# A change to a kernel

A Trainium2 kernel in raw Bass. Each change is traced through the code before it is run; then its result is given, and at the end why.

## The inputs

From the reference program:

~~~python
kernel_name = 'mk_prb_d1_jaxref_r4_4adf6a'
~~~

The reference program's inputs, by name, type and shape:

~~~text
L0_attn_x: float32 [1, 2048, 512]
L0_attn_x_q: float32 [1, 1, 512]
L0_attn_x_k: float32 [1, 1, 512]
L0_attn_x_v: float32 [1, 1, 512]
L0_attn_Wq: float32 [512, 512]
L0_attn_Wk: float32 [512, 512]
L0_attn_Wv: float32 [512, 512]
L0_attn_emb0: float32 [1, 1, 512]
L0_attn_emb1: float32 [1, 1, 512]
L0_ffn_Wr: float32 [64, 512]
L0_ffn_router_bias: float32 [64]
L0_ffn_affinity: float32 [64, 4]
L0_ffn_te_W1: float32 [256, 512]
L0_ffn_te_b1: float32 [256]
L0_ffn_te_W2: float32 [4, 256]
L0_ffn_te_b2: float32 [4]
L0_ffn_Wg: float32 [64, 512, 128]
L0_ffn_Wu: float32 [64, 512, 128]
L0_ffn_Wd: float32 [64, 128, 512]
L0_ffn_Sg: float32 [2, 512, 512]
L0_ffn_Su: float32 [2, 512, 512]
L0_ffn_Sd: float32 [2, 512, 512]
~~~

## The kernel

This version passes the check below. Parts that the changes do not touch are left out, as marked.

~~~python
from contextlib import ExitStack, contextmanager
import concourse.bass as bass
from concourse import mybir
ALU = mybir.AluOpType
ACT = mybir.ActivationFunctionType
AX_X = mybir.AxisListType.X
F32 = mybir.dt.float32
F32R = mybir.dt.float32r
BF16 = mybir.dt.bfloat16
F16 = mybir.dt.float16
I32 = mybir.dt.int32
U32 = mybir.dt.uint32
P = 128
N = 2048
D = 512
DC = D // P
NT = N // P
CH = 512
NCH = N // CH
TPC = CH // P
H = 8
DH = D // H
VW = DH + 1
E = 64
K = 4
F = 128
NS = 8
SLOTS = NT * NS
SCORES_FREE, PROBS_FREE, SUMS_FREE, ROWS_FREE = 2, 4, 2, 2
LIST_SHARE = [[5] * DC, [5] * DC, [8, 8, 8, 0]]
assert sum(map(sum, LIST_SHARE)) == K * NT
WCOLS = DC * 2 * F + D
EPS = 1e-5
THRESHOLD = 0.001
MASKED = -64.0
ND = 4
assert (K * N + E * (P - 1)) // P <= SLOTS <= P
ROW_E0, ROW_E1, ROW_AFF, ROW_RB, ROW_B2 = 0, D, 2 * D, 2 * D + ND * E, 2 * D + ND * E + E
ROW_COLS = ROW_B2 + ND
COL_XQ, COL_XK, COL_XV, COL_B1 = 0, DC, 2 * DC, 3 * DC
COL_COLS = COL_B1 + 2
def at_least(eng, sem, value):
    if not (isinstance(value, int) and value <= 0):
        eng.wait_ge(sem, value)
class Own:
    def __init__(self, eng, sem):
        self.eng, self.sem, self.base, self.n = eng, sem, 0, 0
    def mark(self, ins):
        ins.then_inc(self.sem, 1)
        self.n += 1
    def wait(self):
        self.eng.wait_ge(self.sem, self.base + self.n)
    def step(self, ins):
        self.mark(ins)
        self.wait()
    @contextmanager
    def loop(self, trips, per_trip, first=0):
        outer = self.base + self.n
        with self.eng.Fori(first, first + trips) as i:
            self.base, self.n = outer - first * per_trip + i * per_trip, 0
            yield i
            assert self.n == per_trip, self.n
        self.base, self.n = outer + trips * per_trip, 0
def list_share(m, n):
    share = [LIST_SHARE[m][j] for m in range(3) for j in range(DC)]
    first = sum(share[:m * DC + n])
    return range(first, first + share[m * DC + n])
def slot_steps(step, loop):
    for f in range(NS + 1):
        step(0, f, 0)
    with loop(NT - 2) as i:
        for f in range(1, NS + 1):
            step(i * NS, f, i)
    for f in range(1, NS):
        step((NT - 1) * NS, f, NT - 1)
def build(nc, x, wqkv, cols, rows, wr, te1, te2, wshared, wexperts, out):
    with ExitStack() as ctx:
        def sb(name, shape, dt=F32, phase=ctx):
            return phase.enter_context(nc.sbuf_tensor(name, shape, dt))
        def sem(name):
            return ctx.enter_context(nc.semaphore(name))
        xn_dram = nc.dram_tensor("xn_dram", [N, D], F32, kind="Internal").ap()
        part_dram = nc.dram_tensor("part_dram", [NT, P, D], F32, kind="Internal").ap()
        y_dram = nc.dram_tensor("y_dram", [SLOTS * P, D], F32, kind="Internal").ap()
        xT_dram = nc.dram_tensor("xT_dram", [NT, P, DC, P], F32, kind="Internal").ap()
        q_dram = nc.dram_tensor("q_dram", [D, N], BF16, kind="Internal").ap()
        k_dram = nc.dram_tensor("k_dram", [D, N], BF16, kind="Internal").ap()
        v_dram = nc.dram_tensor("v_dram", [H, P, NT, VW], F32, kind="Internal").ap()
# ... lines 89 to 97 left out
        before = sb("before", [P, P], BF16)
# ... lines 99 to 128 left out
        psum = ctx.enter_context(nc.psum_tensor("psum", [P, 8, CH], F32))
        with ExitStack() as front:
            reg_b = sb("reg_b", [P, NT * D], phase=front)
            reg_c = sb("reg_c", [P, 4608], phase=front)
            XW = N + 8
            xnT = sb("xnT", [P, DC, XW], phase=front)
            w_r = [sb(f"w_r{m}", [P, 2, DC, D], F32R, front) for m in range(3)]
            mix_r = [sb(f"mix_r{b}", [P, 2, DC, CH], F32R, front) for b in range(2)]
            mraw = [sb(f"mraw{b}", [P, DC, CH], phase=front) for b in range(2)]
            bits = [sb("qbits", [P, DC, CH], BF16, front), sb("kbits", [P, DC, CH], BF16, front)]
            vals = sb("vals", [P, H, TPC, VW], phase=front)
        with ExitStack() as early:
# ... lines 141 to 144 left out
            wk_raw = sb("wk_raw", [P, DC, D], phase=early)
        w_raw = [mraw[1], wk_raw, wv_raw]
        with ExitStack() as early:
            for name, shape, dt in (("reg_b__", [P, NT * D], F32), ("reg_c__", [P, 4608], F32), ("xnT__", [P, DC, XW], F32),
# ... lines 149 to 186 left out
            vraw = sb("vraw", [P, 2, NT, VW], phase=end)
            pf = sb("pf", [P, 4, 2, CH], phase=end)
            ph = sb("ph", [P, 4, 2, CH], F32R, end)
            pl = sb("pl", [P, 4, 2, CH], F32R, end)
            v_r = [sb(f"v_r{hh}", [P, 2, NT, VW], F32R, end) for hh in range(2)]
            osb = sb("osb", [VW, 2, CH], phase=end)
            xo = sb("xo", [P, TPC, DH], phase=end)
            rden = sb("rden", [P, TPC], phase=end)
            acc = sb("acc", [P, NT, D], phase=end)
            yrows = sb("yrows", [P, K, D], phase=end)
            ysum = sb("ysum", [P, 2, D], phase=end)
        def gate_up(w, c):
            return w[:, c * 2 * F:(c + 1) * 2 * F]
        def down(w):
            return w[:, DC * 2 * F:WCOLS]
        UP, DOWN, ALL = slice(0, DC * 2 * F), slice(DC * 2 * F, WCOLS), slice(0, WCOLS)
        def as_f32(ap):
            return ap.bitcast(F32)
        x_in = [sem(f"x_in{g}") for g in range(NCH)]
        rows_in, cols_in, te_in, wr_in = sem("rows_in"), sem("cols_in"), sem("te_in"), sem("wr_in")
        w_in = [sem(f"w_in{m}") for m in range(3)]
        dve_own, act_own, pool_own = sem("dve_own"), sem("act_own"), sem("pool_own")
        consts = sem("consts")
        var_eps, rstd_ok, xn_ok, xn_out = sem("var_eps"), sem("rstd_ok"), sem("xn_ok"), sem("xn_out")
        xT_ps, xT_ok, xm_ok = sem("xT_ps"), sem("xT_ok"), sem("xm_ok")
        lg_ps, h1_ps, h1_ok, h1b_ok, z_ps, z_ok, z_exp = (sem(n) for n in (
            "lg_ps", "h1_ps", "h1_ok", "h1b_ok", "z_ps", "z_ok", "z_exp"))
        lg_shift, lg_exp, onehot_ok, rank_ps, count_ps = (sem(n) for n in (
            "lg_shift", "lg_exp", "onehot_ok", "rank_ps", "count_ps"))
        pair_ok, list_ps, eid_ok, eid_ps, idx_ok, eidrow_ok, route_read = (sem(n) for n in (
            "pair_ok", "list_ps", "eid_ok", "eid_ps", "idx_ok", "eidrow_ok", "route_read"))
        qk_read = sem("qk_read")
        xx_ok = sem("xx_ok")
        mixed, mix_high, mix_low = sem("mixed"), sem("mix_high"), sem("mix_low")
        w_high, w_low = [sem(f"w_high{m}") for m in range(3)], [sem(f"w_low{m}") for m in range(3)]
        ones_ok, te2_in = sem("ones_ok"), sem("te2_in")
        scale_ok, v_scaled = sem("scale_ok"), [sem("v_scaled0"), sem("v_scaled1")]
        proj_ps, bits_read, v_read = sem("proj_ps"), sem("bits_read"), sem("v_read")
        sw_in = [sem(f"sw_in{b}") for b in range(2)]
        ew_in = [sem(f"ew_in{r}") for r in range(4)]
        xg_in = [sem(f"xg_in{r}") for r in range(4)]
        bits_ok, bits_out, v_out = sem("bits_ok"), sem("bits_out"), sem("v_out")
        xT_out, xtile_in, gt_ps = sem("xT_out"), sem("xtile_in"), sem("gt_ps")
        x_high, x_low, st_high, st_low = sem("x_high"), sem("x_low"), sem("st_high"), sem("st_low")
        eup_exp, eup_low, edn_high, edn_low = sem("eup_exp"), sem("eup_low"), sem("edn_high"), sem("edn_low")
        sw_high, sw_low = sem("sw_high"), sem("sw_low")
        gu_ps, silu_ok, h_ok, hT_ps, hT_high, hT_low = ([sem(f"{n}_moe"), sem(f"{n}_shared")] for n in (
            "gu_ps", "silu_ok", "h_ok", "hT_ps", "hT_high", "hT_low"))
        y_ps, y_ok, y_out = sem("y_ps"), sem("y_ok"), [sem("y_out0"), sem("y_out1")]
        sh_ps, part_ok, part_out, xt_in = sem("sh_ps"), sem("part_ok"), sem("part_out"), sem("xt_in")
        sh_read = sem("sh_read")
        head_in = [sem("head_in0"), sem("head_in1")]
        acc_in, combined = [sem(f"acc_in{c}") for c in range(NCH)], sem("combined")
        v_high, v_low = [sem("v_high0"), sem("v_high1")], [sem("v_low0"), sem("v_low1")]
        yrows_in, rows_added = sem("yrows_in"), sem("rows_added")
        s_ps, p_exp, p_low, pv_ps, oT_ok, o_ps, o_read, unit_ok, fin_out = (sem(n) for n in (
            "s_ps", "p_exp", "p_low", "pv_ps", "oT_ok", "o_ps", "o_read", "unit_ok", "fin_out"))
        block = ctx.enter_context(nc.Block())
        chunks = list(range(NCH))[::-1]
        units = [(hh, c) for hh in range(2) for c in chunks]
        pairs = [(v, p) for v, (_, c) in enumerate(units) for p in range(2 * (c + 1))]
        NU, NP = len(units), len(pairs)
        first_pair = [min(n for n, (w, _) in enumerate(pairs) if w == v) for v in range(NU)]
        def last_of(v):
            return first_pair[v] + 2 * (units[v][1] + 1)
        def later(steps, v):
            n = last_of(v) + steps
            return n % NP, n >= NP
        SUMS, BACK, ADD = 3, 3, 6
        AHEAD = 3
        ROW_STEPS = (12, 22, 31, 37)
        VALUES_STEPS = (34, 14)
        LEAD = ADD + 1
        def rounds(part, loop):
            part(0, 0, LEAD, None)
            with loop(H // 2 - 1) as m:
                part(m, LEAD, NP, None)
                part(m + 1, 0, LEAD, m)
            part(H // 2 - 1, LEAD, NP, None)
        def low_and_high(n):
            return n % 3 == 2
        def first_column(c, p):
            return CH // 2 if p == 2 * c + 1 else 0
        @block.sync
        def _(sp):
# ... lines 272 to 280 left out
            for m in range(1, 3):
                sp.dma_start(w_raw[m][:, :, :], wqkv[m]).then_inc(w_in[m], 16)
            sp.dma_start(rows_sb[:, :], rows.to_broadcast([P, ROW_COLS])).then_inc(rows_in, 16)
            xnv = xn_dram.rearrange("(t p) d -> p t d", p=P)
            for g in range(NCH):
                sp.wait_ge(xn_ok, (g + 1) * TPC)
                sp.dma_start(xnv[:, g * TPC:(g + 1) * TPC, :], xs[:, g * TPC:(g + 1) * TPC, :]).then_inc(xn_out, 16)
            sp.wait_ge(w_low[1], 1)
            sp.dma_start(te1_sb, te1).then_inc(te_in, 16)
            def load_expert(s, r):
                e = sp.value_load(eid_row[0:1, bass.ds(s, 1)], min_val=0, max_val=E - 1)
                sp.dma_start(eraw[:, r, :], wexperts[bass.ds(e, 1)].rearrange("a p n -> p (a n)")).then_inc(ew_in[r], 16)
            def load_shared(u):
                sp.dma_start(sraw[:, u % 2 * WCOLS:(u % 2 + 1) * WCOLS], wshared[u]).then_inc(sw_in[u % 2], 16)
            def store_bits(c):
                t = slice(c * CH, (c + 1) * CH)
                sp.wait_ge(bits_ok, (c + 1) * 2 * DC)
                for m, d in ((0, q_dram), (1, k_dram)):
                    sp.dma_start(d.rearrange("(c p) n -> p c n", p=P)[:, :, t], bits[m][:, :, :]).then_inc(bits_out, 16)
            def store_values(c):
                sp.wait_ge(v_read, (c + 1) * TPC)
                sp.wait_ge(ones_ok, 1)
                sp.dma_start(v_dram.rearrange("h p t v -> p h t v")[:, :, c * TPC:(c + 1) * TPC],
                             vals[:, :, :, :]).then_inc(v_out, 16)
            for t in range(NT):
                sp.wait_ge(xT_ok, t + 1)
                sp.dma_start(xT_dram[t], xnT[:, :, 1 + t * P:1 + (t + 1) * P]).then_inc(xT_out, 16)
            for c in range(NCH - 1):
                store_bits(c)
                store_values(c)
            sp.wait_ge(xT_out, 16 * NT)
            sp.wait_ge(eidrow_ok, 1)
            sp.wait_ge(route_read, 1)
            sp.wait_ge(mixed, 3 * NCH)
            for s in range(4):
                load_expert(s, s)
            for u in range(2):
                load_shared(u)
            sp.dma_start(xtile[:, :, :], xT_dram[0]).then_inc(xtile_in, 16)
            store_bits(NCH - 1)
            sp.wait_ge(proj_ps, NCH * 3 * DC)
            sp.dma_start(xt[:, :], x[0:P, :]).then_inc(xt_in, 16)
            def load_head(m, hh):
                h = m * 2 + hh
                for dst, d in ((queries, q_dram), (keys, k_dram)):
                    sp.dma_start(dst[:, hh, :], d.rearrange("(h r) n -> h r n", r=DH)[bass.ds(h, 1)].rearrange(
                        "a r n -> r (a n)")).then_inc(head_in[hh], 16)
                sp.dma_start(vraw[:, hh].rearrange("p t v -> p (t v)"), v_dram[bass.ds(h, 1)].rearrange(
                    "a p t v -> p (a t v)")).then_inc(head_in[hh], 16)
            def step(base, f, i):
                s = base + f
                if isinstance(s, int) and s + 2 < NS:
                    sp.wait_ge(sw_low, s + 1)
                    load_shared(s + 2)
                if isinstance(s, int) and s == 1:
                    store_values(NCH - 1)
                if f == 0:
                    return
                if isinstance(s, int) and s == SLOTS - 1:
                    sp.wait_ge(edn_low, SLOTS)
                    sp.wait_ge(eup_low, SLOTS)
                    sp.wait_ge(bits_out, 16 * 2 * NCH)
                    sp.wait_ge(v_out, 16 * NCH)
                    load_head(0, 0)
                    load_head(0, 1)
                sp.wait_ge(y_ok, s)
                sp.dma_start(y_slots[bass.ds(s - 1, 1)].rearrange("a p d -> p (a d)"), ysb[:, (f - 1) % 2, :]).then_inc(
                    y_out[(f - 1) % 2], 16)
                if not isinstance(s, int) or s + 3 < SLOTS:
                    sp.wait_ge(edn_low, s)
                    load_expert(s + 3, (f + 3) % 4)
                if f == 2 and not (isinstance(i, int) and i == NT - 1):
                    sp.wait_ge(st_low, i + 1)
                    sp.dma_start(xtile[:, :, :], xT_dram[bass.ds(i + 1, 1)].rearrange("a p c n -> p (a c) n")).then_inc(xtile_in, 16)
                if f == NS:
                    sp.wait_ge(part_ok, i + 1)
                    sp.dma_start(part_dram[bass.ds(i, 1)].rearrange("a p d -> p (a d)"), psh[:, :]).then_inc(part_out, 16)
                    sp.dma_start(xt[:, :], x[bass.ds((i + 1) * P, P), :]).then_inc(xt_in, 16)
# ... lines 359 to 369 left out
                             part_dram[c * TPC:(c + 1) * TPC].rearrange("t p d -> p t d")).then_inc(acc_in[c], 16)
            with sp.Fori(0, H // 2 - 1) as m:
                for hh in range(2):
                    sp.wait_ge(pv_ps, m * NP + (last_of(NCH * hh + NCH - 1) + PROBS_FREE))
                    load_head(m + 1, hh)
            ov = out.rearrange("(t p) d -> p t d", p=P)
            for heads, units_done in ((slice(0, (H - 1) * DH), H // 2 * NU - 2 * NCH), (slice((H - 1) * DH, D), H // 2 * NU - NCH)):
                for n, c in enumerate(chunks):
                    tiles = slice(c * TPC, (c + 1) * TPC)
                    sp.wait_ge(rows_added, (n + 1) * TPC + ROWS_FREE)
                    sp.wait_ge(unit_ok, units_done + n + 1)
                    sp.dma_start(ov[:, tiles, heads], acc[:, tiles, heads]).then_inc(fin_out, 16)
            sp.wait_ge(fin_out, 16 * 2 * NCH)
        @block.gpsimd
        def _(pool):
            own = Own(pool, pool_own)
            own.mark(pool.memset(ident[:, :], 0.0))
            own.mark(pool.memset(ones_b[:, :], 1.0))
            own.mark(pool.memset(before[:, :], 1.0))
            own.mark(pool.memset(mhalf[:, :], -0.5))
            own.mark(pool.memset(xnT[:, :, 0:1], 0.0))
            own.mark(pool.memset(ones_e[:, :], 1.0))
            own.mark(pool.iota(iota_e[:, :], [[1, E]], base=0, channel_multiplier=0, allow_small_or_imprecise_dtypes=True))
            own.mark(pool.iota(iota_s[:, :], [[1, P]], base=0, channel_multiplier=0, allow_small_or_imprecise_dtypes=True))
            own.mark(pool.iota(tok_i[:, :], [[P, NT]], base=0, channel_multiplier=1, allow_small_or_imprecise_dtypes=True))
            own.step(pool.iota(part_i[:, :], [[0, 1]], base=0, channel_multiplier=1, allow_small_or_imprecise_dtypes=True))
            own.step(pool.affine_select(out=ident[:, :], in_=ident[:, :], compare_op=ALU.not_equal, fill=1.0, base=0,
                                        pattern=[[-1, P]], channel_multiplier=1))
            own.step(pool.affine_select(out=before[:, :], in_=before[:, :], compare_op=ALU.is_gt, fill=0.0, base=0,
                                        pattern=[[1, P]], channel_multiplier=-1))
            pool.tensor_scalar(masked_b[:, :], ident[:, :], MASKED, None, ALU.mult).then_inc(consts, 1)
            def differences(c):
                pool.wait_ge(xT_ok, (c + 1) * TPC)
                at_least(pool, mixed, 3 * c)
                pool.tensor_tensor(xx, xnT[:, :, c * CH:c * CH + CH], xnT[:, :, c * CH + 1:c * CH + CH + 1],
                                   ALU.subtract).then_inc(xx_ok, 1)
            def weights_low(m):
                pool.wait_ge(w_high[m], 1)
                pool.tensor_tensor(w_r[m][:, 1], w_raw[m][:, :, :], as_f32(w_r[m][:, 0]), ALU.subtract).then_inc(w_low[m], 1)
            def input_low(g):
                pool.wait_ge(mix_high, g + 1)
                pool.tensor_tensor(mix_r[g % 2][:, 1], mraw[g % 2][:, :, :], as_f32(mix_r[g % 2][:, 0]),
                                   ALU.subtract).then_inc(mix_low, 1)
            def values_input(c):
                g = 3 * c + 2
                pool.wait_ge(xx_ok, c + 1)
                pool.wait_ge(mix_low, g - 1)
                own.step(pool.tensor_tensor(mraw[g % 2][:, :, :], xx, cols_sb[:, COL_XV:COL_XV + DC].unsqueeze(2).to_broadcast([P, DC, CH]),
                                            ALU.mult))
                pool.tensor_tensor(mraw[g % 2][:, :, :], mraw[g % 2][:, :, :], xnT[:, :, c * CH + 1:c * CH + CH + 1],
                                   ALU.add).then_inc(mixed, 1)
            for g in range(NCH):
                if g == NCH - 1:
                    differences(0)
                pool.wait_ge(var_eps, g + 1)
                t = slice(g * TPC, (g + 1) * TPC)
                pool.tensor_tensor(rstd[:, t], mv[:, t, 1], mhalf[:, :], ALU.pow).then_inc(rstd_ok, 1)
            weights_low(0)
            pool.wait_ge(cols_in, 16)
            for c in range(NCH):
                input_low(3 * c)
                if c == 0:
                    weights_low(1)
                input_low(3 * c + 1)
                values_input(c)
                if c == 0:
                    pool.wait_ge(h1_ps, 1)
                    pool.memset(vals[:, :, :, :].rearrange("p h t v -> p (h t) v")[:, :, DH:VW], 1.0).then_inc(ones_ok, 1)
                    pool.wait_ge(rows_in, 16)
                    pool.tensor_tensor(rows_sb[:, ROW_E1:ROW_E1 + D], rows_sb[:, ROW_E1:ROW_E1 + D],
                                       rows_sb[:, ROW_E0:ROW_E0 + D], ALU.subtract).then_inc(scale_ok, 1)
                input_low(3 * c + 2)
                if c + 1 < NCH:
                    differences(c + 1)
            def gather(s, r):
                own.step(pool.tensor_copy(idx_now[:, r:r + 1], idx[:, bass.ds(s, 1)]))
                pool.nop(nofuse=True)
                pool.indirect_dma_start(out=xg[:, r, :], out_offset=None, in_=xn_dram,
                                        in_offset=bass.IndirectOffsetOnAxis(ap=idx_now[:, r:r + 1], axis=0)).then_inc(
                    xg_in[r], 16)
            pool.wait_ge(xn_out, 16 * NCH)
            pool.wait_ge(idx_ok, 1)
            pool.wait_ge(route_read, 1)
            for s in range(4):
                gather(s, s)
            def step(base, f, i):
                s = base + f
                if f and (not isinstance(s, int) or s + 3 < SLOTS):
                    pool.wait_ge(gt_ps, s)
                    gather(s + 3, (f + 3) % 4)
            slot_steps(step, lambda n: own.loop(n, NS, 1))
            def scale_values(m, hh):
                pool.wait_ge(head_in[hh], m * 48 + 48)
                v = vraw[:, hh, :, 0:DH]
                pool.tensor_tensor(v, v, rows_sb[:, bass.ds(m * (2 * DH) + (ROW_E1 + hh * DH), DH)].unsqueeze(1).to_broadcast([P, NT, DH]),
                                   ALU.mult).then_inc(v_scaled[hh], 1)
            pool.wait_ge(scale_ok, 1)
            scale_values(0, 0)
            pool.wait_ge(y_out[0], 16 * SLOTS // 2)
            pool.wait_ge(y_out[1], 16 * SLOTS // 2)
            pool.wait_ge(part_out, 16 * NT)
            pool.wait_ge(sh_ps, SLOTS)
            pool.nop(nofuse=True).then_inc(combined, 1)
            def experts_sums(m, more):
                for q in range(TPC):
                    if q == 1:
                        scale_values(m, 1)
                    if q == 3 and more:
                        scale_values(m + 1, 0)
                    tile = m * -TPC + (NT - TPC + q)
                    own.step(pool.tensor_copy(idx_now[:, 0:K], sloti[:, bass.ds(tile, 1), :].rearrange("p t k -> p (t k)")))
                    pool.wait_ge(combined, m * TPC + (q + 1))
                    pool.nop(nofuse=True)
                    for k in range(K):
                        pool.indirect_dma_start(
                            out=yrows[:, k, :], out_offset=None, in_=y_dram,
                            in_offset=bass.IndirectOffsetOnAxis(ap=idx_now[:, k:k + 1], axis=0)).then_inc(yrows_in, 16)
                    pool.wait_ge(yrows_in, m * (16 * K * TPC) + 16 * K * (q + 1))
                    pool.wait_ge(rows_added, m * TPC + (q + 1))
                    w = wgt[:, :, bass.ds(tile, 1)].to_broadcast([P, K, D])
                    own.step(pool.tensor_tensor(yrows[:, :, :], yrows[:, :, :], w, ALU.mult))
                    own.step(pool.tensor_tensor(yrows[:, 0:2, :], yrows[:, 0:2, :], yrows[:, 2:4, :], ALU.add))
                    pool.tensor_tensor(ysum[:, q % 2], yrows[:, 0, :], yrows[:, 1, :], ALU.add).then_inc(combined, 1)
            with own.loop(H // 2 - 1, TPC * 3) as m:
                experts_sums(m, True)
            experts_sums(H // 2 - 1, False)
        @block.scalar
        def _(act):
            own = Own(act, act_own)
            def weights_high(m, d):
                act.wait_ge(w_in[m], 16)
                return act.activation(w_r[m][:, 0, d], w_raw[m][:, d], ACT.Copy)
            for t in range(NT):
                act.wait_ge(xT_ps, t + 1)
                act.activation(xnT[:, :, 1 + t * P:1 + (t + 1) * P], psum[:, t % 2, :].rearrange("p (c n) -> p c n", c=DC),
                               ACT.Copy).then_inc(xT_ok, 1)
                if t >= TPC:
                    m, d = divmod(t - TPC, DC)
                    ins = weights_high(m, d)
                    if d == DC - 1:
                        ins.then_inc(w_high[m], 1)
            def input_high(g):
                act.wait_ge(mixed, g + 1)
                at_least(act, proj_ps, (g - 1) * DC)
                act.activation(mix_r[g % 2][:, 0], mraw[g % 2][:, :, :], ACT.Copy).then_inc(mix_high, 1)
            def values(c, tiles=range(TPC)):
                for t in tiles:
                    u = c * 3 * DC + 2 * DC + t
                    act.wait_ge(proj_ps, u + 1)
                    at_least(act, v_out, 16 * c)
                    act.activation(vals[:, :, t, 0:DH],
                                   psum[:, u % 4, :].rearrange("p (h v) -> p h v", h=H), ACT.Sigmoid).then_inc(v_read, 1)
            def projected(c, m):
                for n in range(DC):
                    j, u = (c * 2 + m) * DC + n, (c * 3 + m) * DC + n
                    act.wait_ge(proj_ps, u + 1)
                    at_least(act, bits_read, j - 1)
                    act.activation(qk[:, j % 2], psum[:, u % 4, :], ACT.Copy).then_inc(qk_read, 1)
            input_high(0)
            input_high(1)
            projected(0, 0)
            input_high(2)
            act.wait_ge(h1_ps, 1)
            act.wait_ge(cols_in, 16)
            for j in range(2):
                g = act.activation(h1[:, j:j + 1], psum[:, 6, j:j + 1], ACT.Gelu, bias=cols_sb[:, COL_B1 + j:COL_B1 + j + 1],
                                   scale=1.0 / N)
            g.then_inc(h1_ok, 1)
            projected(0, 1)
            input_high(3)
            values(0, [0, 1])
            act.wait_ge(z_ok, 1)
            act.activation(td[:, 4:8], td[:, 0:4], ACT.Exp, bias=td[:, 8:9], accum_out=td[:, 9:10]).then_inc(z_exp, 1)
            values(0, [2, 3])
            input_high(4)
            act.wait_ge(lg_shift, 1)
            act.activation(ex, ex, ACT.Exp).then_inc(lg_exp, 1)
            for c in range(1, NCH - 1):
                projected(c, 0)
                input_high(3 * c + 2)
                projected(c, 1)
                input_high(3 * c + 3)
                values(c)
                input_high(3 * c + 4)
            projected(NCH - 1, 0)
            input_high(3 * NCH - 1)
            projected(NCH - 1, 1)
            def expert_high(s, f, cols, done, used):
                act.wait_ge(ew_in[f % 4], 16 * (s // 4 + 1) if isinstance(s, int) else (s - f % 4) * 4 + 16)
                at_least(act, used, s - 1)
                act.activation(ew_r[f % 2][:, 0, cols], eraw[:, f % 4, cols], ACT.Copy).then_inc(done, 1)
            def shared_high(u):
                act.wait_ge(sw_in[u % 2], 16 * (u // 2 + 1))
                if u == NS - 1:
                    act.wait_ge(bits_out, 16 * 2 * NCH)
                    act.wait_ge(v_out, 16 * NCH)
                act.activation(sw_r[:, u, 0], sraw[:, u % 2 * WCOLS:(u % 2 + 1) * WCOLS], ACT.Copy).then_inc(sw_high, 1)
            def tokens_high(s, f):
                act.wait_ge(gt_ps, s + 1)
                at_least(act, gu_ps[0], s - 1)
                act.activation(xT_r[:, f % 2, 0], psum[:, 0, :].rearrange("p (c n) -> p c n", c=DC), ACT.Copy).then_inc(x_high, 1)
            def tile_high(i):
                act.wait_ge(xtile_in, i * 16 + 16)
                at_least(act, gu_ps[1], i * NS)
                act.activation(xst_r[:, 0], xtile[:, :, :], ACT.Copy).then_inc(st_high, 1)
            def silu(kind, s):
                act.wait_ge(gu_ps[kind], s + 1)
                at_least(act, h_ok[kind], s)
                act.activation(sg[:, kind], psum[:, 1 + kind, 0:F], ACT.Silu).then_inc(silu_ok[kind], 1)
            def hidden_high(kind, s):
                act.wait_ge(hT_ps[kind], s + 1)
                at_least(act, y_ps if kind == 0 else sh_ps, s)
                act.activation(h_r[:, kind, 0], psum[:, 3 + kind, 0:P], ACT.Copy).then_inc(hT_high[kind], 1)
            def rows_out(y, f):
                act.wait_ge(y_ps, y + 1)
                at_least(act, y_out[f % 2], 16 * (y // 2) if isinstance(y, int) else (y - f % 2) * 8)
                act.activation(ysb[:, f % 2], psum[:, 5 + f % 2, :], ACT.Copy).then_inc(y_ok, 1)
            act.wait_ge(bits_ok, NCH * 2 * DC)
            act.wait_ge(idx_ok, 1)
            act.wait_ge(mixed, 3 * NCH)
            expert_high(0, 0, UP, eup_exp, gu_ps[0])
            expert_high(0, 0, DOWN, edn_high, y_ps)
            values(NCH - 1)
            act.wait_ge(proj_ps, NCH * 3 * DC)
            tile_high(0)
            shared_high(0)
            tokens_high(0, 0)
            def step(base, f, i):
                s = base + f
                more = not isinstance(s, int) or s + 1 < SLOTS
                if more:
                    expert_high(s + 1, f + 1, UP, eup_exp, gu_ps[0])
                silu(0, s)
                if f:
                    hidden_high(1, s - 1)
                if more:
                    tokens_high(s + 1, f + 1)
                if f:
                    rows_out(s - 1, f - 1)
                if more:
                    expert_high(s + 1, f + 1, DOWN, edn_high, y_ps)
                if isinstance(s, int) and s + 1 < NS:
                    shared_high(s + 1)
                silu(1, s)
                hidden_high(0, s)
                if f == NS - 1 and more:
                    tile_high(i + 1)
            slot_steps(step, lambda n: act.Fori(1, 1 + n))
            act.activation(td[:, 0:1], td[:, 9:10], ACT.Exp)
            hidden_high(1, SLOTS - 1)
            rows_out(SLOTS - 1, SLOTS - 1)
            act.wait_ge(edn_low, SLOTS)
            act.wait_ge(eup_low, SLOTS)
# ... lines 623 to 627 left out
            def values_high(m, hh):
                act.wait_ge(v_scaled[hh], m + 1)
                act.activation(v_r[hh][:, 0], vraw[:, hh], ACT.Copy).then_inc(v_high[hh], 1)
            act.nop(nofuse=True).then_inc(p_exp, SCORES_FREE)
            act.nop(nofuse=True).then_inc(oT_ok, SUMS_FREE)
            def sums_out(m, v):
                act.wait_ge(pv_ps, m * NP + (last_of(v) + PROBS_FREE))
                act.wait_ge(o_ps, m * NU + (v + 1))
                act.activation(osb[:, v % 2], psum[0:VW, 4 + v % 2, :], ACT.Copy).then_inc(oT_ok, 1)
            def part(m, a, b, old):
                for n in range(a, b):
# ... lines 639 to 642 left out
                    scores = psum[:, 2 * (n % 2):2 * (n % 2) + 2, o:CH]
                    ins = act.activation(pf[:, n % 4, :, o:CH], scores, ACT.Exp, scale=4.0)
                    if not low_and_high(n):
                        ins = act.activation(ph[:, n % 4, :, o:CH], scores, ACT.Exp, scale=4.0)
                    ins.then_inc(p_exp, 1)
                    if n == 0 and isinstance(m, int):
                        values_high(0, 0)
# ... lines 650 to 669 left out
        def _(pe):
            pe.wait_ge(consts, 1)
            for t in range(NT + 2):
                if t < NT:
                    pe.wait_ge(xn_ok, t + 1)
                    at_least(pe, xT_ok, t - 1)
                    for d in range(DC):
                        mm = pe.transpose(psum[:, t % 2, d * P:(d + 1) * P], xs[:, t, d * P:(d + 1) * P], ident[:, :])
# ... lines 678 to 686 left out
            def in_parts(dst, lhs, rhs, first, last):
                for n, (a, b) in enumerate(((1, 0), (0, 1), (0, 0))):
                    mm = pe.matmul(dst, lhs[a], rhs[b], start=first and n == 0, stop=last and n == 2)
                return mm
            def project(c, m, after=lambda n: None):
                g = 3 * c + m
                pe.wait_ge(w_low[m], 1)
                pe.wait_ge(mix_low, g + 1)
                for n in range(DC):
                    u = g * DC + n
                    if u >= 4:
                        v = u - 4
                        vc, vr = v // (3 * DC), v % (3 * DC)
                        if vr < 2 * DC:
                            pe.wait_ge(qk_read, vc * 2 * DC + vr + 1)
                        else:
                            pe.wait_ge(v_read, vc * TPC + vr - 2 * DC + 1)
                    for d in range(DC):
                        w, x = [w_r[m][:, a, d, :] for a in range(2)], [mix_r[g % 2][:, a, d, :] for a in range(2)]
                        part = slice(n * P, (n + 1) * P)
                        lhs, rhs = ([a[:, part] for a in w], x) if m < 2 else ([a[:, part] for a in x], w)
                        mm = in_parts(psum[:, u % 4, :], lhs, rhs, d == 0, d == DC - 1)
                    mm.then_inc(proj_ps, 1)
                    after(n)
            project(0, 0)
# ... lines 712 to 728 left out
            for m, w in ((0, before), (1, ones_b)):
                for b in range(2):
                    for k in range(K):
                        mm = pe.matmul(psum[:, 4 + 2 * m + b, :], w[:, :], oh[:, k, b * 8:(b + 1) * 8, :].rearrange("p t e -> p (t e)"),
                                       start=k == 0, stop=k == K - 1)
                mm.then_inc(count_ps if m else rank_ps, 1)
            project(1, 2)
            for m in range(3):
# ... lines 737 to 739 left out
            def listed(m, n):
                for j in list_share(m, n):
                    pe.wait_ge(pair_ok, j + 1)
                    pe.matmul(psum[:, 4, 0:P], list_a[:, j % 8, :], list_b[:, j % 8, :], start=j == 0,
                              stop=j == K * NT - 1).then_inc(list_ps, 1)
            for m in range(3):
                project(3, m, lambda n: listed(m, n))
            def transpose_tokens(s, f):
                pe.wait_ge(xg_in[f % 4], 16 * (s // 4 + 1) if isinstance(s, int) else (s - f % 4) * 4 + 16)
                at_least(pe, x_low, s)
                for d in range(DC):
                    mm = pe.transpose(psum[:, 0, d * P:(d + 1) * P], xg[:, f % 4, d * P:(d + 1) * P], ident[:, :])
                mm.then_inc(gt_ps, 1)
            def up(kind, s, lhs, w):
                at_least(pe, h_ok[kind], s)
                for d in range(DC):
                    mm = in_parts(psum[:, 1 + kind, 0:2 * F], [lhs[:, a, d, :] for a in range(2)],
                                  [gate_up(w[:, b], d) for b in range(2)], d == 0, d == DC - 1)
                mm.then_inc(gu_ps[kind], 1)
            def transpose_hidden(kind, s):
                pe.wait_ge(h_ok[kind], s + 1)
                at_least(pe, hT_low[kind], s)
                pe.transpose(psum[:, 3 + kind, 0:P], hb[:, kind, :], ident[:, :]).then_inc(hT_ps[kind], 1)
            def down_expert(y, f):
                pe.wait_ge(edn_low, y + 1)
                pe.wait_ge(hT_low[0], y + 1)
                at_least(pe, y_ok, y - 1)
                w = ew_r[f % 2]
                in_parts(psum[:, 5 + f % 2, :], [h_r[:, 0, a, :] for a in range(2)], [down(w[:, b]) for b in range(2)],
                         True, True).then_inc(y_ps, 1)
            def down_shared(y, f, tile):
                pe.wait_ge(hT_low[1], y + 1)
                u = f % NS
                if u == 0:
                    at_least(pe, sh_read, tile)
                in_parts(psum[:, 7, :], [h_r[:, 1, a, :] for a in range(2)], [down(sw_r[:, u, b]) for b in range(2)],
                         u == 0, u == NS - 1).then_inc(sh_ps, 1)
# ... lines 777 to 781 left out
            def step(base, f, i):
                s = base + f
                pe.wait_ge(x_low, s + 1)
                pe.wait_ge(eup_low, s + 1)
                up(0, s, xT_r[:, f % 2], ew_r[f % 2])
                if f:
                    down_expert(s - 1, f - 1)
                    transpose_hidden(1, s - 1)
                u = f % NS
                tile = i if f < NS else i + 1
                if not isinstance(s, int) or s + 1 < SLOTS:
                    transpose_tokens(s + 1, f + 1)
                if u == 0:
                    pe.wait_ge(st_low, tile + 1)
                if isinstance(s, int) and s < NS:
                    pe.wait_ge(sw_low, s + 1)
                up(1, s, xst_r, sw_r[:, u])
                if f:
                    down_shared(s - 1, f - 1, i)
                transpose_hidden(0, s)
# ... lines 802 to 841 left out
            def back(m, v):
                pe.wait_ge(oT_ok, m * NU + (v + 1 + SUMS_FREE))
                pe.wait_ge(o_read, m * NU + (v + 1))
                for t in range(TPC):
                    mm = pe.transpose(psum[:, 6 + v % 2, t * VW:(t + 1) * VW], osb[:, v % 2, t * P:(t + 1) * P], ident[0:VW, 0:VW])
                mm.then_inc(o_ps, 1)
            def part(m, a, b, old):
                for n in range(a, b):
                    if n + AHEAD < NP:
                        scores(m, n + AHEAD)
                    elif not (isinstance(m, int) and m == H // 2 - 1):
                        scores(m + 1, n + AHEAD - NP)
                    weighted(m, n)
                    for v in range(NU):
                        if later(BACK, v) == (n, False):
                            back(m, v)
                        if later(BACK, v) == (n, True) and old is not None:
                            back(old, v)
            for n in range(AHEAD):
                scores(0, n)
            rounds(part, lambda trips: pe.Fori(0, trips))
            for v in range(NU):
                if later(BACK, v)[1]:
                    back(H // 2 - 1, v)
        @block.vector
        def _(dve):
            own = Own(dve, dve_own)
            for g in range(NCH):
                dve.wait_ge(x_in[g], 16)
                for t in range(g * TPC, (g + 1) * TPC):
                    own.mark(dve.bn_stats(stats[:, t, :], xs[:, t, :]))
                own.wait()
                for t in range(g * TPC, (g + 1) * TPC):
                    own.mark(dve.bn_aggr(mv[:, t, :], stats[:, t, :]))
                own.wait()
                v = mv[:, g * TPC:(g + 1) * TPC, 1]
                dve.tensor_scalar(v, v, EPS, None, ALU.add).then_inc(var_eps, 1)
                if g:
                    normalise(dve, g - 1, rstd_ok, xn_ok, xs, mv, rstd)
            normalise(dve, NCH - 1, rstd_ok, xn_ok, xs, mv, rstd)
            def shift_mix(m, c):
                g = 3 * c + m
                dve.wait_ge(xx_ok, c + 1)
                at_least(dve, mix_low, g - 1)
                if g == 1:
                    dve.wait_ge(w_low[0], 1)
                for d in range(DC):
                    ins = dve.scalar_tensor_tensor(mraw[g % 2][:, d], xx[:, d], cols_sb[:, m * DC + d:m * DC + d + 1],
                                                   xnT[:, d, c * CH + 1:(c + 1) * CH + 1], ALU.mult, ALU.add)
                ins.then_inc(mixed, 1)
            def trigger(m, c, after=lambda n: None):
                for n in range(DC):
                    j = (c * 2 + m) * DC + n
                    dve.wait_ge(qk_read, j + 1)
                    own.mark(dve.tensor_scalar(low, qk[:, j % 2], THRESHOLD, 0.5, ALU.is_gt, ALU.subtract))
                    dve.tensor_scalar(high, qk[:, j % 2], -THRESHOLD, 0.5, ALU.is_ge, ALU.subtract).then_inc(bits_read, 1)
                    dve.wait_ge(bits_read, j + 1)
                    own.wait()
                    at_least(dve, bits_out, 16 * 2 * c)
                    dve.tensor_tensor_scan(bits[m][:, n, :], high, low, bits[m][:, n, CH - 1:CH] if c else -0.5,
                                           ALU.min, ALU.max).then_inc(bits_ok, 1)
                    dve.wait_ge(bits_ok, j + 1)
                    after(n)
            dve.wait_ge(cols_in, 16)
            shift_mix(0, 0)
            shift_mix(1, 0)
            for g in range(NCH):
                dve.wait_ge(xT_ok, (g + 1) * TPC)
                own.mark(dve.tensor_reduce(xm[:, g, :], xnT[:, :, 1 + g * CH:1 + (g + 1) * CH], AX_X, ALU.add))
            own.wait()
            own.step(dve.tensor_tensor(xm[:, 0:2, :], xm[:, 0:2, :], xm[:, 2:4, :], ALU.add))
            dve.tensor_tensor(xm[:, 0, :], xm[:, 0, :], xm[:, 1, :], ALU.add).then_inc(xm_ok, 1)
            dve.wait_ge(w_high[2], 1)
            dve.tensor_tensor(w_r[2][:, 1], w_raw[2][:, :, :], as_f32(w_r[2][:, 0]), ALU.subtract).then_inc(w_low[2], 1)
            dve.wait_ge(w_low[2], 1)
            trigger(0, 0)
            dve.wait_ge(h1_ok, 1)
            for j in range(2):
                ins = dve.tensor_copy(h1b[:, j, :], h1[:, j:j + 1].to_broadcast([P, P]))
            ins.then_inc(h1b_ok, 1)
            shift_mix(0, 1)
            trigger(1, 0)
            shift_mix(1, 1)
# ... lines 925 to 951 left out
            for k in range(K):
                ins = dve.tensor_tensor(oh[:, k], iota_e[:, :].unsqueeze(1).to_broadcast([P, NT, E]),
                                        topf[:, :, k:k + 1].to_broadcast([P, NT, E]), ALU.is_equal)
            ins.then_inc(onehot_ok, 1)
            for m in range(2):
                trigger(m, 1)
# ... lines 958 to 970 left out
            def pair(n):
                t, k = n // K, n % K
                at_least(dve, list_ps, n - 7)
                dve.tensor_scalar(list_a[:, n % 8, :], iota_s[:, :], lof[:, k, t:t + 1], None, ALU.is_equal)
                dve.tensor_scalar(list_b[:, n % 8, :], iota_s[:, :], hif[:, k, t:t + 1], tok_i[:, t:t + 1],
                                  ALU.is_equal, ALU.mult).then_inc(pair_ok, 1)
# ... lines 977 to 1008 left out
            def pairs_of(m, n):
                for j in list_share(m, n):
                    pair(j)
# ... lines 1012 to 1018 left out
            def expert_low(s, f, cols, high, done):
                dve.wait_ge(high, s + 1)
                dve.tensor_tensor(ew_r[f % 2][:, 1, cols], eraw[:, f % 4, cols], as_f32(ew_r[f % 2][:, 0, cols]),
                                  ALU.subtract).then_inc(done, 1)
            def shared_low(u):
                dve.wait_ge(sw_high, u + 1)
                dve.tensor_tensor(sw_r[:, u, 1], sraw[:, u % 2 * WCOLS:(u % 2 + 1) * WCOLS], as_f32(sw_r[:, u, 0]),
                                  ALU.subtract).then_inc(sw_low, 1)
            def tokens_low(s, f):
                dve.wait_ge(x_high, s + 1)
                dve.tensor_tensor(xT_r[:, f % 2, 1], psum[:, 0, :].rearrange("p (c n) -> p c n", c=DC),
                                  as_f32(xT_r[:, f % 2, 0]), ALU.subtract).then_inc(x_low, 1)
            def tile_low(i):
                dve.wait_ge(st_high, i + 1)
                dve.tensor_tensor(xst_r[:, 1], xtile[:, :, :], as_f32(xst_r[:, 0]),
                                  ALU.subtract).then_inc(st_low, 1)
            def hidden(kind, s):
                dve.wait_ge(silu_ok[kind], s + 1)
                at_least(dve, hT_ps[kind], s)
                dve.tensor_tensor(hb[:, kind], psum[:, 1 + kind, F:2 * F], sg[:, kind], ALU.mult).then_inc(h_ok[kind], 1)
            def hidden_low(kind, s):
                dve.wait_ge(hT_high[kind], s + 1)
                dve.tensor_tensor(h_r[:, kind, 1], psum[:, 3 + kind, 0:P], as_f32(h_r[:, kind, 0]),
                                  ALU.subtract).then_inc(hT_low[kind], 1)
            def shared_out(i):
                dve.wait_ge(sh_ps, (i + 1) * NS)
                dve.wait_ge(xt_in, 16 * (i + 1))
                at_least(dve, part_out, 16 * i)
                dve.tensor_tensor(psh[:, :], psum[:, 7, :], xt[:, :], ALU.add).then_inc(sh_read, 1)
                dve.wait_ge(sh_read, i + 1)
                dve.tensor_tensor(psh[:, :], psh[:, :], rows_sb[:, ROW_E0:ROW_E0 + D], ALU.add).then_inc(part_ok, 1)
# ... lines 1050 to 1054 left out
            def step(base, f, i):
                s = base + f
                more = not isinstance(s, int) or s + 1 < SLOTS
                if more:
                    expert_low(s + 1, f + 1, UP, eup_exp, eup_low)
                hidden(0, s)
                if f:
                    hidden_low(1, s - 1)
                if more:
                    tokens_low(s + 1, f + 1)
                    expert_low(s + 1, f + 1, DOWN, edn_high, edn_low)
                hidden(1, s)
                hidden_low(0, s)
                if f == NS:
                    shared_out(i)
                if isinstance(s, int) and s + 1 < NS:
                    shared_low(s + 1)
                if f == NS - 1 and more:
                    tile_low(i + 1)
# ... lines 1074 to 1079 left out
            def add_rows(m, q):
                tile = m * -TPC + (NT - TPC + q)
                dve.wait_ge(combined, m * TPC + (q + 2))
                dst = acc[:, bass.ds(tile, 1), :].rearrange("p a d -> p (a d)")
                dve.tensor_tensor(dst, dst, ysum[:, q % 2], ALU.add).then_inc(rows_added, 1)
                dve.wait_ge(rows_added, m * TPC + (q + 1 + ROWS_FREE))
            def values_low(m, hh):
                dve.wait_ge(v_high[hh], m + 1)
                dve.tensor_tensor(v_r[hh][:, 1], vraw[:, hh], as_f32(v_r[hh][:, 0]), ALU.subtract).then_inc(v_low[hh], 1)
            def add(m, v):
                hh, c = units[v]
                dve.wait_ge(o_ps, m * NU + (v + 1 + SUMS_FREE))
                o = psum[:, 6 + v % 2, 0:TPC * VW].rearrange("p (t v) -> p t v", v=VW)
                own.step(dve.reciprocal(rden[:, :], o[:, :, DH]))
                dve.tensor_tensor(xo[:, :, :], o[:, :, 0:DH], rden[:, :].unsqueeze(2).to_broadcast([P, TPC, DH]), ALU.mult).then_inc(o_read, 1)
                dve.wait_ge(o_read, m * NU + (v + 1 + SUMS_FREE))
                dst = acc[:, c * TPC:(c + 1) * TPC, bass.ds(m * (2 * DH) + hh * DH, DH)]
                dve.tensor_tensor(dst, dst, xo[:, :, :], ALU.add).then_inc(unit_ok, 1)
                dve.wait_ge(unit_ok, m * NU + (v + 1))
# ... lines 1099 to 1127 left out
def normalise(dve, g, rstd_ok, xn_ok, xs, mv, rstd):
    dve.wait_ge(rstd_ok, g + 1)
    for t in range(g * TPC, (g + 1) * TPC):
        dve.tensor_scalar(xs[:, t, :], xs[:, t, :], mv[:, t, 0:1], rstd[:, t:t + 1], ALU.subtract, ALU.mult).then_inc(xn_ok, 1)
def kernel(**inputs):
# ... lines 1133 to 1135 left out
    def get(name):
        return np.asarray(inputs[name])
    def rows_to_partitions(w):
        return w.reshape(DC, P, w.shape[1]).transpose(1, 0, 2)
    def unit_weights(gate, up, down):
        u = gate.shape[0]
        gu = np.stack([gate.reshape(u, DC, P, F), up.reshape(u, DC, P, F)], axis=3)
        gu = gu.transpose(0, 2, 1, 3, 4).reshape(u, P, DC * 2 * F)
        return np.concatenate([gu, down], axis=2)
    def split_shared(w):
        return w.reshape(2, D, NS // 2, F).transpose(0, 2, 1, 3).reshape(NS, D, F)
    def by_partition(v):
        return v.reshape(-1, P).T
# ... lines 1149 to 1162 left out
    aps = [nc.dram_tensor(n, a.shape, mybir.dt.from_np(a.dtype), kind="ExternalInput").ap() for n, a in arrays.items()]
    aps.append(nc.dram_tensor("out", (N, D), F32, kind="ExternalOutput").ap())
# ... lines 1165 to 1168 left out
~~~

## The check

Each version is built for the chip and then run in the instruction-level simulator with its race detector on. The run must end, and the outputs must be finite and agree with the reference within bounds. A version can fail by a data race, a semaphore race, a deadlock, NaN or inf, wrong values, a read of memory that it has not written, or a refusal by the build. The simulator fills memory that was never written with NaN and refuses most reads of bytes that still belong to an earlier tile. The race detector takes semaphore waits and drains, with what follows from them, as order. Queue order serves between TensorE's matmuls and transposes, except in the row-tile case below; on another engine it does not order a compute instruction's write after an earlier compute instruction's read, whatever the distance. It also counts as data races, when nothing orders them, two engines on one PSUM bank and 32-partition quadrant, reads included; two matmuls from different row tiles of one tiling mode into one bank and quadrant; and two Pool instructions in which different Q7 cores both read or both write the same 16 partitions, the cores being counted from each operand's start partition. A wait on an engine's compute instruction covers its earlier compute instructions. Most reads of SBUF or PSUM bytes last written under another tensor's name are refused, padding included.

## Change 1, to the kernel above

~~~diff
--- before.py
+++ after.py
@@ -217,7 +217,7 @@
             "pair_ok", "list_ps", "eid_ok", "eid_ps", "idx_ok", "eidrow_ok", "route_read"))
         qk_read = sem("qk_read")
         xx_ok = sem("xx_ok")
-        mixed, mix_high, mix_low = sem("mixed"), sem("mix_high"), sem("mix_low")
+        mixed, mix_high, mix_low = [sem(f"mixed{m}") for m in range(3)], sem("mix_high"), sem("mix_low")
         w_high, w_low = [sem(f"w_high{m}") for m in range(3)], [sem(f"w_low{m}") for m in range(3)]
         ones_ok, te2_in = sem("ones_ok"), sem("te2_in")
         scale_ok, v_scaled = sem("scale_ok"), [sem("v_scaled0"), sem("v_scaled1")]
@@ -311,7 +311,8 @@
             sp.wait_ge(xT_out, 16 * NT)
             sp.wait_ge(eidrow_ok, 1)
             sp.wait_ge(route_read, 1)
-            sp.wait_ge(mixed, 3 * NCH)
+            for m in range(3):
+                sp.wait_ge(mixed[m], NCH)
             for s in range(4):
                 load_expert(s, s)
             for u in range(2):
@@ -400,7 +401,8 @@
             pool.tensor_scalar(masked_b[:, :], ident[:, :], MASKED, None, ALU.mult).then_inc(consts, 1)
             def differences(c):
                 pool.wait_ge(xT_ok, (c + 1) * TPC)
-                at_least(pool, mixed, 3 * c)
+                for m in range(2):
+                    at_least(pool, mixed[m], c)
                 pool.tensor_tensor(xx, xnT[:, :, c * CH:c * CH + CH], xnT[:, :, c * CH + 1:c * CH + CH + 1],
                                    ALU.subtract).then_inc(xx_ok, 1)
             def weights_low(m):
@@ -417,7 +419,7 @@
                 own.step(pool.tensor_tensor(mraw[g % 2][:, :, :], xx, cols_sb[:, COL_XV:COL_XV + DC].unsqueeze(2).to_broadcast([P, DC, CH]),
                                             ALU.mult))
                 pool.tensor_tensor(mraw[g % 2][:, :, :], mraw[g % 2][:, :, :], xnT[:, :, c * CH + 1:c * CH + CH + 1],
-                                   ALU.add).then_inc(mixed, 1)
+                                   ALU.add).then_inc(mixed[2], 1)
             for g in range(NCH):
                 if g == NCH - 1:
                     differences(0)
@@ -430,17 +432,19 @@
                 input_low(3 * c)
                 if c == 0:
                     weights_low(1)
-                input_low(3 * c + 1)
-                values_input(c)
-                if c == 0:
+                    input_low(1)
+                    values_input(0)
                     pool.wait_ge(h1_ps, 1)
                     pool.memset(vals[:, :, :, :].rearrange("p h t v -> p (h t) v")[:, :, DH:VW], 1.0).then_inc(ones_ok, 1)
                     pool.wait_ge(rows_in, 16)
                     pool.tensor_tensor(rows_sb[:, ROW_E1:ROW_E1 + D], rows_sb[:, ROW_E1:ROW_E1 + D],
                                        rows_sb[:, ROW_E0:ROW_E0 + D], ALU.subtract).then_inc(scale_ok, 1)
-                input_low(3 * c + 2)
+                else:
+                    values_input(c)
+                    input_low(3 * c + 1)
                 if c + 1 < NCH:
                     differences(c + 1)
+                input_low(3 * c + 2)
             def gather(s, r):
                 own.step(pool.tensor_copy(idx_now[:, r:r + 1], idx[:, bass.ds(s, 1)]))
                 pool.nop(nofuse=True)
@@ -496,6 +500,10 @@
         @block.scalar
         def _(act):
             own = Own(act, act_own)
+            def input_high(g):
+                act.wait_ge(mixed[g % 3], g // 3 + 1)
+                at_least(act, proj_ps, (g - 1) * DC)
+                act.activation(mix_r[g % 2][:, 0], mraw[g % 2][:, :, :], ACT.Copy).then_inc(mix_high, 1)
             def weights_high(m, d):
                 act.wait_ge(w_in[m], 16)
                 return act.activation(w_r[m][:, 0, d], w_raw[m][:, d], ACT.Copy)
@@ -503,15 +511,13 @@
                 act.wait_ge(xT_ps, t + 1)
                 act.activation(xnT[:, :, 1 + t * P:1 + (t + 1) * P], psum[:, t % 2, :].rearrange("p (c n) -> p c n", c=DC),
                                ACT.Copy).then_inc(xT_ok, 1)
-                if t >= TPC:
+                if TPC <= t < 3 * TPC:
                     m, d = divmod(t - TPC, DC)
                     ins = weights_high(m, d)
                     if d == DC - 1:
                         ins.then_inc(w_high[m], 1)
-            def input_high(g):
-                act.wait_ge(mixed, g + 1)
-                at_least(act, proj_ps, (g - 1) * DC)
-                act.activation(mix_r[g % 2][:, 0], mraw[g % 2][:, :, :], ACT.Copy).then_inc(mix_high, 1)
+                if t == NT - 3:
+                    input_high(0)
             def values(c, tiles=range(TPC)):
                 for t in tiles:
                     u = c * 3 * DC + 2 * DC + t
@@ -525,8 +531,10 @@
                     act.wait_ge(proj_ps, u + 1)
                     at_least(act, bits_read, j - 1)
                     act.activation(qk[:, j % 2], psum[:, u % 4, :], ACT.Copy).then_inc(qk_read, 1)
-            input_high(0)
             input_high(1)
+            for d in range(DC):
+                ins = weights_high(2, d)
+            ins.then_inc(w_high[2], 1)
             projected(0, 0)
             input_high(2)
             act.wait_ge(h1_ps, 1)
@@ -586,7 +594,8 @@
                 act.activation(ysb[:, f % 2], psum[:, 5 + f % 2, :], ACT.Copy).then_inc(y_ok, 1)
             act.wait_ge(bits_ok, NCH * 2 * DC)
             act.wait_ge(idx_ok, 1)
-            act.wait_ge(mixed, 3 * NCH)
+            for m in range(3):
+                act.wait_ge(mixed[m], NCH)
             expert_high(0, 0, UP, eup_exp, gu_ps[0])
             expert_high(0, 0, DOWN, edn_high, y_ps)
             values(NCH - 1)
@@ -888,7 +897,7 @@
                 for d in range(DC):
                     ins = dve.scalar_tensor_tensor(mraw[g % 2][:, d], xx[:, d], cols_sb[:, m * DC + d:m * DC + d + 1],
                                                    xnT[:, d, c * CH + 1:(c + 1) * CH + 1], ALU.mult, ALU.add)
-                ins.then_inc(mixed, 1)
+                ins.then_inc(mixed[m], 1)
             def trigger(m, c, after=lambda n: None):
                 for n in range(DC):
                     j = (c * 2 + m) * DC + n
~~~

### Trace

1. The hunks, in order.
 - `mixed` becomes three semaphores, two more names than before.
 - SP waits `mixed[m] >= NCH` for each m before the expert loads.
 - `differences(c)` waits `mixed[0] >= c` and `mixed[1] >= c` before writing `xx`.
 - `values_input` increments `mixed[2]`.
 - Pool chunk loop: for c >= 1 `values_input(c)` moves ahead of `input_low(3c+1)`; for every c `differences(c+1)` moves ahead of `input_low(3c+2)`.
 - ACT: `input_high` is defined earlier and waits `mixed[g % 3] >= g // 3 + 1`. `weights_high` inside the transpose loop covers only m = 0, 1.
 - `input_high(0)` runs after t = 13; `weights_high(2, d)` runs after `input_high(1)`.
 - ACT's later wait on `mixed` becomes three waits; `shift_mix` increments `mixed[m]`.

2. Counting on the split semaphores. `shift_mix(0,c)` and `shift_mix(1,c)` on DVE raise `mixed[0]` and `mixed[1]`; only Pool raises `mixed[2]`. Each therefore has one producing engine, in chunk order. For g = 0, 5, 11, `input_high` waits `mixed[0]>=1`, `mixed[2]>=2`, `mixed[2]>=4`, the counts after chunks 0, 1 and 3. The final value is 4 = NCH on each, matching SP and ACT. The semaphore lists add up to about 130 names, below the 256 on the core, of which some are reserved. No wait has two possible producers.

3. Is `xx` overwritten while chunk c is still being read? Its readers are `shift_mix(0,c)`, `shift_mix(1,c)` and the first instruction of `values_input(c)`. `differences(c+1)` waits `mixed[0] >= c+1` and `mixed[1] >= c+1`, covering DVE. The Pool read is an `own.step`, whose wait precedes `differences(c+1)` in program order for c = 0, 1 and 2. Dropping the third count loses nothing.

4. `mraw` reuse with `values_input(c)` earlier. For c = 1, g = 5 and the buffer is `mraw[1]`, last holding g = 3. Its readers are `input_high(3)` and `input_low(3)`. The wait `mix_low >= g - 1` is 4, which `input_low(3)` supplies, and that followed `mix_high >= 4`. For c = 3, g = 11, the wait is 10, given by `input_low(9)`, just issued. For c = 0, g = 2, it is 1, from `input_low(0)`. The two Pool instructions on `mraw` are separated by the own wait. DVE's `shift_mix(0,2)`, g = 6, needs `mix_low >= 5`, so g = 4 has left `mraw[0]`. The buffers hold.

5. Can the new Pool order stop? c = 0: `input_low(0)` needs `mix_high` 1; `weights_low(1)` needs `w_high[1]`, from t = 11; `input_low(1)` needs `mix_high` 2, given by `input_high(1)` after t = 15. `values_input(0)` then gives `mixed[2]` = 1, and `input_high(2)` follows with `proj_ps >= 4`. `differences(1)` needs `mixed[1] >= 1`, which `input_high(1)` already required. c = 1: `values_input(1)` needs only 4 on `mix_low`; `input_low(4)` needs `shift_mix(1,1)`, which needs `mix_low >= 3`, from the previous trip. c = 3 adds no `differences`. Each moved wait is met by something already needed earlier.

6. Can ACT at t = 13 stop on `mixed[0] >= 1`? `shift_mix(0,0)` follows all of `normalise` and `cols_in`, then needs `xx_ok` 1. Pool's `differences(0)` needs `xT_ok` 4, and `rstd` for g = 3 follows it. DVE needs nothing from ACT after tile 3 to reach it. PE at t = 15 needs `xT_ok >= 14`, which ACT's t = 13 copy gave before the stop. No cycle forms.

7. Late `weights_high(2, ...)`. DVE waits `w_high[2]` after the `xm` sums, which need `xT_ok` 16 and the two `shift_mix` calls of chunk 0. ACT reaches the four copies after `input_high(1)`, whose `mixed[1]` comes before that wait. The count of 1 is placed on the last copy, and a wait on it covers the earlier three. `w_raw[2]` is then read again by DVE to make `w_low[2]`, so a writer of these bytes correctly ordered behind that DVE read is also behind ACT's. `project(0,2)` waits `w_low[2]`. `trigger(0,0)` comes after DVE's own `w_low[2]` wait.

8. What did the old place of `input_high(0)` order as a side effect? `mix_low >= 1` formerly implied that all sixteen ACT copies out of PSUM were complete; now it covers t <= 13. `project(0,0)` writes banks 0 and 1 with u = 0 and 1, and ACT's copies t = 14 and 15 read those banks. Queue order across PE and ACT gives nothing, and the skill's PSUM page makes such an overlap a collision. Is there another wait? The PE loop runs `for t in range(NT + 2)` with transposes only under `if t < NT`, so trips 16 and 17 do work lagging by two tiles. Lines 678 to 686 are left out; work there on tile 15 of `xnT` would need `xT_ok >= 16`, which covers both reads. The printed wait `xT_ok >= t - 1` reaches 14 only. This stays unproved by printed lines, though the two trailing trips fit that wait.

9. The other implied order is `w_low[1]`, since Pool issues `weights_low(1)` after `input_low(0)`. SP's `te1` load uses it. If `te1_sb` shared bytes with `xs`, the PE transposes of tiles 14 and 15 would now be uncovered. The wait itself names the reader of `wk_raw`, and that is unchanged. `te1_sb`'s declaration is left out.

10. New early operands: `mix_r[0][:, 0]` is written by ACT from `mraw[0]`, both SBUF, and `mraw[0]` is written by `shift_mix(0,0)` before its count. `shift_mix(0,0)` reads `xnT` columns 1 to 512, complete at `xT_ok` 4 behind `xx_ok`. `proj_ps` for g = 0 is a negative bound and needs no wait. Later, `input_high(g)` still waits for the projections of g - 2.

11. Weighing: counts, buffers and progress all close. The riskiest new access is `project(0,0)` into banks 0 and 1 against ACT's last two copies; the two trailing PE trips are the likely closure, with the exact line left out. The forecast is a pass, with a bank conflict there as the main remaining risk.

Verdict before the run: it passes the check (chance of passing: 77 in 100).

### Result

The version passed the check.

## Why change 1 passed

A near version failed with a semaphore race:

~~~text
SemaphoreRace: Pool (I-836) increments semaphore 143:mixed from 8 to 9 and is not ordered after Activation (I-1572)'s wait for it >= 8, which can be met by DVE (I-6480) (incremented it to 8) and also by this update: on hardware the wait may pass after either.
~~~

From that version to this one (the hunks that bear on the fault; 3 others are left out):

~~~diff
--- before.py
+++ after.py
@@ -218,5 +218,5 @@
         qk_read = sem("qk_read")
         xx_ok = sem("xx_ok")
-        mixed, mix_high, mix_low = sem("mixed"), sem("mix_high"), sem("mix_low")
+        mixed, mix_high, mix_low = [sem(f"mixed{m}") for m in range(3)], sem("mix_high"), sem("mix_low")
         w_high, w_low = [sem(f"w_high{m}") for m in range(3)], [sem(f"w_low{m}") for m in range(3)]
         ones_ok, te2_in = sem("ones_ok"), sem("te2_in")
@@ -418,5 +420,5 @@
                                             ALU.mult))
                 pool.tensor_tensor(mraw[g % 2][:, :, :], mraw[g % 2][:, :, :], xnT[:, :, c * CH + 1:c * CH + CH + 1],
-                                   ALU.add).then_inc(mixed, 1)
+                                   ALU.add).then_inc(mixed[2], 1)
             for g in range(NCH):
                 if g == NCH - 1:
@@ -500,5 +502,5 @@
             own = Own(act, act_own)
             def input_high(g):
-                act.wait_ge(mixed, g + 1)
+                act.wait_ge(mixed[g % 3], g // 3 + 1)
                 at_least(act, proj_ps, (g - 1) * DC)
                 act.activation(mix_r[g % 2][:, 0], mraw[g % 2][:, :, :], ACT.Copy).then_inc(mix_high, 1)
@@ -895,5 +898,5 @@
                     ins = dve.scalar_tensor_tensor(mraw[g % 2][:, d], xx[:, d], cols_sb[:, m * DC + d:m * DC + d + 1],
                                                    xnT[:, d, c * CH + 1:(c + 1) * CH + 1], ALU.mult, ALU.add)
-                ins.then_inc(mixed, 1)
+                ins.then_inc(mixed[m], 1)
             def trigger(m, c, after=lambda n: None):
                 for n in range(DC):
~~~

The place where it could most easily have broken is the count on `mixed`. With the new Pool order, `values_input(c)` precedes `input_low(3c+1)` for c >= 1, so on one semaphore raised by both DVE (`shift_mix`) and Pool (`values_input`) neither ACT's wait in `input_high(3c+1)` nor the DVE increment it counts would be ordered before Pool's increment.

The near version shows it. ACT's wait for 8 is `input_high(7)`, with g = 7: chunk 2, m = 1, from DVE. Pool's increment from 8 to 9 is `values_input(2)`, g = 8. In `values_input`, `pool.wait_ge(mix_low, g - 1)` asks for 7, which `input_low(6)` gives; `input_low(7)`, which follows ACT's wait, now comes later on Pool. So Pool's increment is ordered neither after that wait nor after DVE's increment to 8, and the wait for 8 could be met by Pool's increment standing in for DVE's.

The passing version splits the semaphore: `.then_inc(mixed[2], 1)` on Pool, `ins.then_inc(mixed[m], 1)` on DVE, and ACT waits `mixed[g % 3], g // 3 + 1`. Each semaphore then has one producer, in chunk order, so each value names one chunk's input. The rule comes from the message: a wait that one increment is meant to meet must not also be meetable by another that is ordered neither after the wait nor after the increments it counts.

On a chip. No chip run of this version is shown, and a pass in the simulator leaves that open.

The trace in hindsight. The forecast was right, and step 2 decided it: "Each therefore has one producing engine". It did not say that the reordered Pool loop makes the single counter racy. Step 5 has no false count: `input_high(1)` requires `mixed[1] >= 1`. Step 8 rested on left-out PE lines; the pass shows that the checker found those bank 0 and 1 reads ordered, though not by which line. Step 9 rested on an unprinted declaration of `te1_sb`; the pass settles it for the checker.

To carry over. When a change lets one engine's increment run ahead of another's on a shared counting semaphore, check for each wait whether another increment, ordered neither after it nor after the increments it counts, could also meet it; where the increments are on compute instructions, as here, one semaphore per producing engine removes the doubt.
